# A change to a kernel

A Trainium2 kernel in Tile for eight cores. Each change is traced through the code before it is run; then its result is given, and at the end why.

## The inputs

From the reference program:

~~~python
kernel_name = 'mk_cond_seq_d2_seqx_r4_610567'
~~~

The reference program's inputs, by name, type and shape, before any split over the cores:

~~~text
x: bfloat16 [8, 256, 288]
cond_1152: bfloat16 [8, 288]
L0_cond_qkv_w: bfloat16 [288, 864]
L0_cond_qkv_b: bfloat16 [864]
L0_cond_proj_w: bfloat16 [288, 288]
L0_cond_proj_b: bfloat16 [288]
L0_cond_fc1_w: bfloat16 [288, 1152]
L0_cond_fc1_b: bfloat16 [1152]
L0_cond_fc2_w: bfloat16 [1152, 288]
L0_cond_fc2_b: bfloat16 [288]
L0_cond_ada_w: bfloat16 [288, 1728]
L0_cond_ada_b: bfloat16 [1728]
L1_cond_g1: bfloat16 [1]
L1_cond_g2: bfloat16 [1]
L1_cond_qkv_w: bfloat16 [864, 288]
L1_cond_qkv_b: bfloat16 [864]
L1_cond_qg: bfloat16 [1]
L1_cond_kg: bfloat16 [1]
L1_cond_proj_w: bfloat16 [288, 288]
L1_cond_proj_b: bfloat16 [288]
L1_cond_fc1_w: bfloat16 [1152, 288]
L1_cond_fc1_b: bfloat16 [1152]
L1_cond_fc2_w: bfloat16 [288, 1152]
L1_cond_fc2_b: bfloat16 [288]
L1_cond_ada_w: bfloat16 [1728, 288]
L1_cond_ada_b: bfloat16 [1728]
~~~

## The kernel

This version passes the check below.

~~~python
import math
from contextlib import ExitStack
import concourse.tile as tile
import concourse.bass as bass
from concourse import mybir
from concourse.masks import make_identity
from concourse.replica_groups import get_cc_xor_peer_info
dt = mybir.dt
A = mybir.ActivationFunctionType
O = mybir.AluOpType
X = mybir.AxisListType.X
BF = dt.bfloat16
F32 = dt.float32
D = 288
H = 16
DH = 18
GROUPS = [list(range(8))]
def input_shard_spec():
    b = ("core_a", "core_b", "hbm")
    return {
        "x": (b, None, None),
        "L1_cond_qkv_w": (b, None),
        "L1_cond_proj_w": (b, None),
        "L1_cond_ada_w": (b, None),
        "L1_cond_ada_b": (b,),
    }
def view(base, *dims):
    return bass.AP(tensor=base.tensor, offset=base.offset, ap=[list(base.ap[0])] + [list(d) for d in dims])
def kernel(tc, ins, outs):
    nc = tc.nc
    V, S, T, G = nc.vector, nc.scalar, nc.tensor, nc.gpsimd
    def preload(name):
        return tc.keep_in_program_order(S.preload_act_table_set(name)).ins
    KC = (96, 96, 97)
    with tc.sbuf_pool(name="cst", bufs=1) as cst, \
         tc.sbuf_pool(name="wts", bufs=1) as wts, \
         tc.sbuf_pool(name="act", bufs=1) as act, \
         tc.sbuf_pool(name="tmp", bufs=3) as tmp, \
         tc.tile_pool(name="drm", bufs=1, space=bass.MemoryType.DRAM) as drm, \
         tc.psum_pool(name="pm", bufs=2) as pm, \
         tc.psum_pool(name="pv", bufs=2) as pv:
        ident = cst.tile([128, 128], BF, name="ident")
        make_identity(nc, ident[:])
        own = cst.tile([8, 9], BF, name="own")
        dpid = V.partition_id()
        tc.keep_in_program_order(V.tensor_copy(own[:, 0:8], ident[0:8, 0:8]))
        own_ = V.tensor_copy(own[:, 8:9], ident[0:8, bass.ds(dpid, 1)])
        S.preload_act_table_set("natural_log_exp_and_others")
        def rows96(t, src, lo=0, hi=None, eng=nc.sync):
            eng.dma_start(out=t[0:96, :, lo:hi], in_=src.rearrange("(c p) d -> p c d", p=96)[:, :, lo:hi])
        def row(dst, src, eng=nc.sync):
            eng.dma_start(out=dst, in_=src[:].unsqueeze(0))
        call = cst.tile([8, D], BF, name="call")
        xbf = act.tile([128, 2, D], BF, name="xbf")
        ada0 = wts.tile([97, 3, 6 * D], BF, name="ada0")
        wqkv0 = wts.tile([97, 3, 3 * D + 16], BF, name="wqkv0")
        G.memset(wqkv0[:, :, 3 * D:], 0.0)
        nc.scalar.dma_start(out=call[:], in_=ins["cond_1152"][:, :])
        nc.sync.dma_start(out=xbf[:].rearrange("p u d -> p (u d)"), in_=ins["x"][0].rearrange("(p u) d -> p (u d)", u=2))
        rows96(ada0, ins["L0_cond_ada_w"], 0, 2 * D, nc.scalar)
        row(ada0[96:97, 2, :], ins["L0_cond_ada_b"])
        row(wqkv0[96:97, 2, 0:3 * D], ins["L0_cond_qkv_b"])
        rows96(wqkv0, ins["L0_cond_qkv_w"], 0, 3 * D)
        sa_ = wts.tile([108, 2, D], BF, name="sa_")
        nc.sync.dma_start(out=sa_[:], in_=ins["L1_cond_ada_w"].rearrange("(c p) d -> p c d", p=108))
        aT1 = wts.tile([97, 3, 216], BF, name="aT1")
        row(aT1[96:97, 2, :], ins["L1_cond_ada_b"])
        sq_ = wts.tile([108, D], BF, name="sq_")
        nc.sync.dma_start(out=sq_[:], in_=ins["L1_cond_qkv_w"][:, :])
        sp_ = wts.tile([36, D], BF, name="sp_")
        nc.sync.dma_start(out=sp_[:], in_=ins["L1_cond_proj_w"][:, :])
        pid = nc.sync.partition_id()
        s1_ = wts.tile([128, 2, D], BF, name="s1_")
        nc.sync.dma_start(out=s1_[:, 0, :], in_=ins["L1_cond_fc1_w"][bass.ds(pid * 128, 128), :])
        nc.sync.dma_start(out=s1_[:, 1, :], in_=ins["L1_cond_fc1_w"][1024:1152, :])
        s2_ = wts.tile([96, 3, 2, 128], BF, name="s2_")
        f2v = ins["L1_cond_fc2_w"].rearrange("(c p) d -> p c d", p=96)
        nc.sync.dma_start(out=s2_[:, :, 0, :], in_=f2v[:, :, bass.ds(pid * 128, 128)])
        nc.sync.dma_start(out=s2_[:, :, 1, :], in_=f2v[:, :, 1024:1152])
        wp0 = wts.tile([72, 4, D], BF, name="wp0")
        wpv = ins["L0_cond_proj_w"].rearrange("(g f u d) n -> u g f d n", g=2, f=4, u=2)
        for c in range(4):
            nc.sync.dma_start(out=wp0[:, c, :], in_=wpv[c // 2, c % 2])
        bp0 = wts.tile([1, D], BF, name="bp0")
        row(bp0[:], ins["L0_cond_proj_b"])
        rows96(ada0, ins["L0_cond_ada_w"], 2 * D, 6 * D)
        w10 = wts.tile([97, 3, 4 * D], BF, name="w10")
        rows96(w10, ins["L0_cond_fc1_w"], 0, 4 * D)
        row(w10[96:97, 2, :], ins["L0_cond_fc1_b"])
        w20 = wts.tile([128, 9, D], BF, name="w20")
        nc.sync.dma_start(out=w20[:], in_=ins["L0_cond_fc2_w"].rearrange("(c p) d -> p c d", p=128))
        b20 = wts.tile([1, D], BF, name="b20")
        row(b20[:], ins["L0_cond_fc2_b"])
        NR = 272
        wA = wts.tile([97, 8, 3, NR], BF, name="wA")
        for lo, n, nm in ((0, 108, "qkv"), (108, 128, "fc1"), (236, 36, "proj")):
            nc.sync.dma_start(out=wA[96:97, :, 2, lo:lo + n],
                              in_=ins["L1_cond_%s_b" % nm][0:8 * n].rearrange("(o r n) -> o r n", o=1, r=8))
        w18 = wts.tile([97, 3, 128], BF, name="w18")
        row(w18[96:97, 2, :], ins["L1_cond_fc1_b"][1024:1152])
        w2A = wts.tile([128, 8, D], BF, name="w2A")
        w28 = wts.tile([128, D], BF, name="w28")
        b21 = wts.tile([1, D], BF, name="b21")
        row(b21[:], ins["L1_cond_fc2_b"])
        gv = cst.tile([128, 4], BF, name="gv")
        for i, n in enumerate(("g1", "g2", "qg", "kg")):
            nc.sync.dma_start(out=gv[:, i:i + 1], in_=ins["L1_cond_" + n][:].unsqueeze(0).to_broadcast([128, 1]))
        wz = cst.tile([128, 256], BF, name="wz")
        V.memset(wz[:], 0.0)
        epst = cst.tile([128, 1], F32, name="epst")
        V.memset(epst[:], 1e-6)
        mhalf = cst.tile([128, 1], F32, name="mhalf")
        V.memset(mhalf[:], -0.5)
        ln256 = cst.tile([128, 1], F32, name="ln256")
        V.memset(ln256[:], 0.5 * math.log(65536.0))
        ones = cst.tile([96, 128], BF, name="ones")
        V.memset(ones[:], 1.0)
        ones128 = cst.tile([128, 1], BF, name="ones128")
        V.memset(ones128[:], 1.0)
        oh = cst.tile([128, H, 8], BF, name="oh")
        nb = cst.tile([128, 128], BF, name="nb")
        for j in range(4):
            r = slice(32 * j, 32 * j + 32)
            G.tensor_copy(oh[r], ident[r, 32 * j:32 * j + 8].unsqueeze(1).to_broadcast([32, H, 8]))
        G.tensor_scalar(nb[:], oh[:].rearrange("p a m -> p (a m)"), -1.0, 1e30, O.add, O.mult)
        xq = cst.tile([128, 3, 128], BF, name="xq")
        for r in (1, 2, 3):
            G.tensor_copy(xq[:, r - 1], view(ident[:, 32 * r:32 * r + 1], [-64 if r & 2 else 64, 2],
                                             [-32 if r & 1 else 32, 2], [1, 32]))
        perm = cst.tile([128, 4, 128], BF, name="perm")
        for j in range(4):
            for r in range(4):
                s = j ^ r
                G.tensor_copy(view(perm[:, j, 8 * s:8 * s + 1], [32, 4], [1, 8]),
                              view(ident[:, 32 * r:32 * r + 1], [8, 4], [1, 8]))
        def warm(n, p=None):
            p = pv.tile([128, 256], F32, name="pv") if p is None else p
            for _ in range(n):
                m = tc.keep_in_program_order(T.matmul(p[:], lhsT=wz[:, 0:128], rhs=wz[:], start=True, stop=True))
            return m.ins
        warm(10)
        scA = cst.tile([97, 3, 9], BF, name="scA")
        G.memset(scA[96:97], 1.0)
        with tc.high_priority():
            pt = pm.tile([96, 3, 9], F32, name="pm")
            for c in range(3):
                T.matmul(pt[:, c, :], lhsT=call[:, 96 * c:96 * c + 96], rhs=own[:], start=True, stop=True)
            warmed = warm(8)
            e = cst.tile([96, 3, 9], F32, name="e")
            V.tensor_scalar(e[:], pt[:], -80.0, None, O.max)
            S.activation(e[:], e[:], A.Exp, scale=-1.0)
            V.tensor_scalar(e[:], e[:], 1.0, None, O.add)
            V.reciprocal(e[:], e[:])
            V.tensor_tensor(scA[0:96], pt[:], e[:], O.mult)
        def ada_cols(w, mts, out):
            p = pm.tile([96, 18], F32, name="pm")
            for mt in mts:
                for c in range(3):
                    T.matmul(p[:, mt:mt + 1], lhsT=w[0:KC[c], c, mt * 96:(mt + 1) * 96], rhs=scA[0:KC[c], c, 8:9],
                             start=(c == 0), stop=(c == 2))
            V.tensor_copy(out[:, mts[0]:mts[-1] + 1], p[:, mts[0]:mts[-1] + 1])
        xr = act.tile([128, 2, D], F32, name="xr")
        G.tensor_copy(xr[:], xbf[:])
        def new_hT():
            hT = tmp.tile([97, 3, 256], BF, name="hT", bufs=4)
            G.memset(hT[96:97, 2, :], 1.0)
            return hT
        def norm_first(hT, onep, shift):
            pt = [pm.tile([96, 2, 256], BF, name="pm") for _ in range(2)]
            rs = tmp.tile([128, 2], F32, name="rs2")
            mv = tmp.tile([128, 2, 2], F32, name="mv2")
            for t in range(2):
                st = tmp.tile([128, 6], F32, name="st")
                V.bn_stats(st[:], xbf[:, t, :])
                V.bn_aggr(mv[:, t, :], st[:])
            S.activation(rs[:], mv[:, :, 1], A.Ln, bias=epst[:])
            S.activation(rs[:], rs[:], A.Exp, scale=-0.5)
            for t in range(2):
                xn = tmp.tile([128, D], BF, name="xn")
                V.tensor_scalar(xn[:], xbf[:, t, :], mv[:, t, 0:1], rs[:, t:t + 1], O.subtract, O.mult)
                for c in range(3):
                    T.transpose(pt[c % 2][:, c // 2, 128 * t:128 * t + 128], xn[:, c * 96:(c + 1) * 96], ident[:])
            for c in range(3):
                o = view(hT[0:96, c, 0:1], [128, 2], [8, 8], [64, 2], [1, 8])
                i = view(pt[c % 2][:, c // 2, 0:1], [128, 2], [16, 8], [8, 2], [1, 8])
                if c == 1:
                    S.activation(o, i, A.Identity, scale=onep[:, c:c + 1], bias=shift[:, c:c + 1])
                else:
                    V.tensor_scalar(o, i, onep[:, c:c + 1], shift[:, c:c + 1], O.mult, O.add)
        def norm_T(t, layer, hT, onep, shift, gain=None, act_rs=True, act_c=1):
            xn = tmp.tile([128, D], BF, name="xn")
            rs = tmp.tile([128, 1], F32, name="rs")
            mv = tmp.tile([128, 2], F32, name="mv")
            if layer == 0:
                st = tmp.tile([128, 6], F32, name="st")
                V.bn_stats(st[:], xr[:, t, :])
                V.bn_aggr(mv[:], st[:])
            else:
                sq = tmp.tile([128, D], F32, name="sq")
                S.activation(sq[:], xr[:, t, :], A.Square, accum_out=rs[:])
            yield
            if layer == 0:
                S.activation(rs[:], mv[:, 1:2], A.Ln, bias=epst[:])
                S.activation(rs[:], rs[:], A.Exp, scale=-0.5)
            elif act_rs:
                V.tensor_scalar(rs[:], rs[:], 1e-24, None, O.max)
                S.activation(rs[:], rs[:], A.Ln, scale=65536.0)
                S.activation(rs[:], rs[:], A.Exp, scale=-0.5, bias=ln256[:])
            else:
                G.tensor_scalar(rs[:], rs[:], 1e-24, None, O.max)
                G.tensor_tensor(rs[:], rs[:], mhalf[:], O.pow)
            yield
            if layer == 0:
                V.tensor_scalar(xn[:], xr[:, t, :], mv[:, 0:1], rs[:], O.subtract, O.mult)
            else:
                V.tensor_scalar(xn[:], xr[:, t, :], rs[:], gain, O.mult, O.mult)
            yield
            pt = [pm.tile([96, 2, 128], BF, name="pm") for _ in range(2)]
            for c in range(3):
                T.transpose(pt[c % 2][:, c // 2, :], xn[:, c * 96:(c + 1) * 96], ident[:])
            yield
            for c in range(3):
                o, i = hT[0:96, c, 128 * t:128 * t + 128], pt[c % 2][:, c // 2, :]
                if c == act_c:
                    S.activation(o, i, A.Identity, scale=onep[:, c:c + 1], bias=shift[:, c:c + 1])
                else:
                    V.tensor_scalar(o, i, onep[:, c:c + 1], shift[:, c:c + 1], O.mult, O.add)
            yield
        lall = cst.tile([128, 4, 16], F32, name="lall")
        def attn0(pb, hT, wp, bp, safe=False, fill=None):
            qkv = act.tile([128, 3, 4, 4, 64], BF, name="qkv0")
            fill = fill or {}
            def then(k):
                if k in fill:
                    fill[k]()
            def proj(s, ah):
                p = (pv if s == 2 else pb).tile([128, 2, 4, 64], F32, name="pv" if s == 2 else "pb")
                for a in range(2):
                    for c in range(3):
                        for jj in range(4):
                            o = s * D + (8 * ah + 4 * a + jj) * DH
                            rhs = view(hT[0:KC[c], c, 64 * jj:64 * jj + 1], [-128 if jj & 2 else 128, 2],
                                       [-64 if jj & 1 else 64, 2], [1, 64])
                            T.matmul(p[32 * jj:32 * jj + 32, a], lhsT=wqkv0[0:KC[c], c, o:o + 32], rhs=rhs,
                                     start=(c == 0), stop=(c == 2))
                return p
            def evac(cp, p, s, ah):
                cp(qkv[:, s, :, 2 * ah:2 * ah + 2, :].rearrange("p r a c -> p a r c"), p[:])
            def shift(cp, s, lo, hi):
                p = pb.tile([128, 2, 256], F32, name="pb")
                for r in range(lo, hi):
                    T.matmul(p[:, r - lo], lhsT=xq[:, r - 1], rhs=qkv[:, s, r].rearrange("p a c -> p (a c)"),
                             start=True, stop=True)
                cp(qkv[:, s, lo:hi].rearrange("p r a c -> p r (a c)"), p[:, 0:hi - lo])
            evac(V.tensor_copy, proj(1, 0), 1, 0)
            evac(S.copy, proj(1, 1), 1, 1)
            evac(V.tensor_copy, proj(0, 0), 0, 0)
            evac(S.copy, proj(0, 1), 0, 1)
            shift(V.tensor_copy, 1, 1, 3)
            shift(S.copy, 1, 3, 4)
            shift(V.tensor_copy, 0, 1, 2)
            shift(S.copy, 0, 2, 4)
            def grp(s, rows, f):
                return view(qkv[rows, s, 0, 0, f:f + 1], [8, 128])
            if safe:
                mx = tmp.tile([128, 128], BF, name="mx")
                V.memset(mx[:], 0.0)
                for f in range(8):
                    for j in range(4):
                        p = pb.tile([128, 128], F32, name="pb")
                        r = slice(32 * j, 32 * j + 8)
                        T.matmul(p[:], lhsT=oh[r].rearrange("p a m -> p (a m)"), rhs=nb[r], start=True, stop=False)
                        r = slice(32 * j, 32 * j + DH)
                        T.matmul(p[:], lhsT=grp(0, r, f), rhs=grp(1, r, f), start=False, stop=True)
                        V.tensor_reduce(mx[:, 32 * j + f:32 * j + f + 1], p[:], axis=X, op=O.max)
                pt = pm.tile([128, 128], BF, name="pm")
                T.transpose(pt[:], mx[:], ident[:])
                nmx = tmp.tile([128, 128], BF, name="nmx")
                V.tensor_scalar(nmx[:], pt[:], -1.0, None, O.mult)
            sps, pes = {}, {}
            def mask(ih, j):
                sps[ih, j] = pb.tile([128, 4, 128], F32, name="pb")
                r = slice(32 * j, 32 * j + 8)
                T.matmul(sps[ih, j][:], lhsT=oh[r].rearrange("p a m -> p (a m)"),
                         rhs=nb[r].unsqueeze(1).to_broadcast([8, 4, 128]), start=True, stop=False)
            def score(ih, js):
                for i in range(4):
                    for j in js:
                        r = slice(32 * j, 32 * j + DH)
                        T.matmul(sps[ih, j][:, i, :], lhsT=grp(1, r, 4 * ih + i), rhs=grp(0, r, 4 * ih + i),
                                 start=False, stop=(i == 3 and not safe))
                        if safe:
                            r, g = slice(32 * j, 32 * j + 8), 32 * j + 4 * ih + i
                            T.matmul(sps[ih, j][:, i, :], lhsT=ident[r, g:g + 1].to_broadcast([8, 128]), rhs=nmx[r],
                                     start=False, stop=(i == 3))
                for j in js:
                    pe = tmp.tile([128, 4, 128], BF, name="pe", bufs=8)
                    S.activation(pe[:], sps[ih, j][:], A.Exp, scale=DH ** -0.5)
                    pes[ih, j] = pe
            ve = act.tile([128, 8, 4, DH + 1], BF, name="ve")
            if safe:
                V.memset(ve[:, :, :, DH:DH + 1], 1.0)
            else:
                G.memset(ve[:, :, :, DH:DH + 1], 1.0)
            def v_T(ih):
                pt = pm.tile([128, 4, 4, 32], BF, name="pm")
                for i in range(4):
                    T.transpose(pt[:, i].rearrange("p j d -> p (j d)"), grp(2, slice(0, 128), 4 * ih + i), ident[:])
                for r in range(4):
                    rr = slice(32 * r, 32 * r + 32)
                    V.tensor_copy(
                        ve[rr, 4 * ih:4 * ih + 4, :, 0:DH],
                        view(pt[rr, 0, r, 0:1], [128, 4], [-64 if r & 2 else 64, 2], [-32 if r & 1 else 32, 2], [1, DH]))
            evac(V.tensor_copy, proj(2, 0), 2, 0)
            for j in range(4):
                mask(0, j)
            then("warm")
            score(0, range(4))
            evac(V.tensor_copy, proj(2, 1), 2, 1)
            then("gate")
            for j in (0, 1):
                mask(1, j)
            score(1, (0, 1))
            v_T(0)
            for j in (2, 3):
                mask(1, j)
            score(1, (2, 3))
            v_T(1)
            o = [pv.tile([128, 16, DH + 1], F32, name="pv") for _ in range(2)]
            at = tmp.tile([128, 2, 2, 8, DH], BF, name="at")
            def weigh(ih, j):
                for i in range(4):
                    T.matmul(o[j // 2][:, (j % 2) * 8 + ih * 4 + i, :], lhsT=pes[ih, j][:, i, :],
                             rhs=ve[:, 4 * ih + i, j, :], start=True, stop=True)
            then("warm1")
            for j in range(4):
                weigh(0, j)
            then("gate1")
            for j in range(4):
                weigh(1, j)
            ou = [o[u][:].rearrange("p (b f) d -> p b f d", b=2) for u in range(2)]
            rc = [tmp.tile([128, 2, 8, 1], F32, name="rc") for _ in range(2)]
            for u in range(2):
                V.reciprocal(rc[u][:], ou[u][:, :, :, DH:DH + 1])
            for u in range(2):
                V.tensor_tensor(at[:, :, u], ou[u][:, :, :, 0:DH], rc[u][:].to_broadcast([128, 2, 8, DH]), O.mult)
            for u in range(2):
                V.tensor_copy(lall[:, u].rearrange("p (b f o) -> p b f o", b=2, o=1), ou[u][:, :, :, DH:DH + 1])
            then("cols")
            aT = tmp.tile([72, 4, 256], BF, name="aT0")
            pt = [pm.tile([72, 4, 128], BF, name="pm") for _ in range(2)]
            for u in range(2):
                for b in range(2):
                    for c in (2 * u, 2 * u + 1):
                        T.transpose(pt[b][:, c], at[:, b, u, 4 * (c % 2):4 * (c % 2) + 4, :].rearrange("p f d -> p (f d)"),
                                    perm[:, 2 * u + b, :])
            for b in range(2):
                (V.tensor_copy if b else S.copy)(aT[:, :, 128 * b:128 * b + 128], pt[b][:])
            then("share")
            def out(t):
                p = pv.tile([128, D], F32, name="pv")
                T.matmul(p[:], lhsT=ones[0:1, :], rhs=bp[:], start=True, stop=False)
                for c in range(4):
                    T.matmul(p[:], lhsT=aT[:, c, t * 128:(t + 1) * 128], rhs=wp[:, c, :], start=False, stop=(c == 3))
                V.tensor_tensor(xr[:, t, :], xr[:, t, :], p[:], O.add)
            return out
        qn = act.tile([128, 2, 32, 32], BF, name="qn")
        V.memset(qn[:], 0.0)
        v = act.tile([128, 2, H, DH + 1], BF, name="v1")
        V.memset(v[:, :, :, DH:DH + 1], 1.0)
        def attn1(pb, hT, wp, safe=False, fill=None):
            fill = fill or {}
            def then(k):
                if k in fill:
                    fill[k]()
            qk = act.tile([128, 4, 2, 256], BF, name="qk")
            rn = tmp.tile([128, 2, 32], F32, name="rn")
            p, sq = {}, {}
            def project(t):
                p[t] = [pb.tile([128, 432], F32, name="pb") for _ in range(2)]
                for i in range(2):
                    for c in range(3):
                        T.matmul(p[t][i][:], lhsT=hT[0:KC[c], c, t * 128:(t + 1) * 128],
                                 rhs=wA[0:KC[c], 4 * i:4 * i + 4, c, 0:108], start=(c == 0), stop=(c == 2))
            def squares(t):
                sq[t] = tmp.tile([128, 576], F32, name="sqk")
                S.activation(sq[t][:, 0:432], p[t][0][:], A.Square)
                S.activation(sq[t][:, 432:576], p[t][1][:, 0:144], A.Square)
                S.copy(v[:, t, :, 0:DH], p[t][1][:, 144:432].rearrange("p (h d) -> p h d", h=H))
            def lengths(t):
                s3 = sq[t][:].rearrange("p (h d) -> p h d", d=DH)
                V.tensor_reduce(rn[:, t, 0:24], s3[:, 0:24], axis=X, op=O.add)
                V.tensor_reduce(rn[:, t, 24:32], s3[:, 24:32], axis=X, op=O.add)
                V.tensor_scalar(rn[:, t], rn[:, t], 1e-24, None, O.max)
                S.activation(rn[:, t], rn[:, t], A.Ln, scale=65536.0)
                S.activation(rn[:, t], rn[:, t], A.Exp, scale=-0.5, bias=ln256[:])
                if safe:
                    V.tensor_scalar(rn[:, t, 0:16], rn[:, t, 0:16], gs[:, 2:3], None, O.mult)
            def scale(t):
                for i, (lo, n) in enumerate(((0, 24), (24, 8))):
                    V.tensor_tensor(qn[:, t, lo:lo + n, 0:DH], p[t][i][:, 0:n * DH].rearrange("p (h d) -> p h d", d=DH),
                                    rn[:, t, lo:lo + n].unsqueeze(2).to_broadcast([128, n, DH]), O.mult)
            def qk_T(t, gs_, cp):
                pt = pm.tile([128, len(gs_), 2, 128], BF, name="pm")
                for k, g in enumerate(gs_):
                    for s in range(2):
                        T.transpose(pt[:, k, s], qn[:, t, 16 * s + 4 * g:16 * s + 4 * g + 4, :].rearrange("p h d -> p (h d)"),
                                    ident[:])
                cp(qk[:, gs_[0]:gs_[-1] + 1, :, 128 * t:128 * t + 128], pt[:])
            at = tmp.tile([128, 2, H, DH], BF, name="at")
            aT = tmp.tile([97, 3, 256], BF, name="aT")
            G.memset(aT[96:97, 2, :], 1.0)
            sps = {}
            def score(hp):
                g, j0 = hp // 2, 2 * (hp % 2)
                sp = sps[hp] = ps.tile([128, 2, 2, 256], F32, name="ps")
                for kt in range(2):
                    for j in (j0, j0 + 1):
                        r = slice(32 * j, 32 * j + DH)
                        T.matmul(sp[:, j - j0, kt, :], lhsT=qk[r, g, 1, kt * 128:(kt + 1) * 128], rhs=qk[r, g, 0, :],
                                 start=True, stop=not safe)
                        if safe:
                            rm = slice(32 * j, 32 * j + 4)
                            T.matmul(sp[:, j - j0, kt, :], lhsT=ident[rm, 32 * j + g:32 * j + g + 1].to_broadcast([4, 128]),
                                     rhs=nmx[rm].rearrange("p t q -> p (t q)"), start=False, stop=True)
            project(0)
            then("wait0")
            yield
            squares(0)
            lengths(0)
            yield
            scale(0)
            project(1)
            squares(1)
            lengths(1)
            qk_T(0, (0, 1), S.copy)
            qk_T(0, (2, 3), S.copy)
            scale(1)
            then("wait1")
            yield
            for g in range(4):
                qk_T(1, (g,), V.tensor_copy)
                if g == 0 and not safe:
                    heads = ExitStack()
                    ps = heads.enter_context(tc.psum_pool(name="ps", bufs=2, reuse_waits="tile"))
                    score(0)
            if safe:
                mx = tmp.tile([128, 2, 128], BF, name="mx1")
                V.memset(mx[:], 0.0)
                for h in range(H):
                    r = slice(32 * (h % 4), 32 * (h % 4) + DH)
                    for t in range(2):
                        pp = pv.tile([128, 256], F32, name="pv")
                        T.matmul(pp[:], lhsT=qk[r, h // 4, 0, t * 128:(t + 1) * 128], rhs=qk[r, h // 4, 1, :],
                                 start=True, stop=True)
                        V.tensor_reduce(mx[:, t, 32 * (h % 4) + h // 4:32 * (h % 4) + h // 4 + 1], pp[:], axis=X, op=O.max)
                pt = pm.tile([128, 2, 128], BF, name="pm")
                for t in range(2):
                    T.transpose(pt[:, t], mx[:, t], ident[:])
                nmx = tmp.tile([128, 2, 128], BF, name="nmx1")
                V.tensor_scalar(nmx[:], pt[:], -1.0, None, O.mult)
            if safe:
                heads = ExitStack()
                ps = heads.enter_context(tc.psum_pool(name="ps", bufs=2))
                score(0)
            def at_T(c):
                pt = pm.tile([96, 256], BF, name="pm")
                for t in range(2):
                    T.transpose(pt[:, 128 * t:128 * t + 128], at[:, t].rearrange("p h d -> p (h d)")[:, c * 96:(c + 1) * 96], ident[:])
                V.tensor_copy(aT[0:96, c, :], pt[:])
            score(1)
            for hp in range(8):
                if 2 * hp in (0, 8, 14):
                    lo, n = 2 * hp, {0: 8, 8: 6, 14: 2}[2 * hp]
                    o = pv.tile([128, 2, n, DH + 1], F32, name="pv")
                pe = tmp.tile([128, 2, 2, 256], BF, name="pe1")
                if safe:
                    S.activation(pe[:], sps[hp][:], A.Exp)
                else:
                    S.activation(pe[:], sps[hp][:], A.Exp, scale=gs[:, 2:3])
                if hp < 6:
                    score(hp + 2)
                for j in range(2):
                    h = 2 * hp + j
                    for t in range(2):
                        for kt in range(2):
                            T.matmul(o[:, t, h - lo, :], lhsT=pe[:, j, kt, t * 128:(t + 1) * 128], rhs=v[:, kt, h, :],
                                     start=(kt == 0), stop=(kt == 1))
                then("head%d" % hp)
                if hp in (3, 6, 7):
                    rc = tmp.tile([128, 2, n, 1], F32, name="rc%d" % n)
                    V.reciprocal(rc[:], o[:, :, :, DH:DH + 1])
                    V.tensor_tensor(at[:, :, lo:lo + n], o[:, :, :, 0:DH], rc[:].to_broadcast([128, 2, n, DH]), O.mult)
                    V.tensor_copy(lall[:, 2 + lo // 8].rearrange("p (t h o) -> p t h o", t=2, o=1)[:, :, lo % 8:lo % 8 + n],
                                  o[:, :, :, DH:DH + 1])
                if hp == 4:
                    at_T(0)
            at_T(1)
            at_T(2)
            heads.close()
            for t in range(2):
                pp = pv.tile([128, D], F32, name="pv")
                for c in range(3):
                    T.matmul(pp[:], lhsT=aT[0:KC[c], c, t * 128:(t + 1) * 128], rhs=wp[0:KC[c], :, c, :],
                             start=(c == 0), stop=(c == 2))
                V.tensor_tensor(xr[:, t, :], xr[:, t, :], pp[:], O.add)
            yield
        def mlp(pb, t, hT, w1, w2, b2, func, out):
            m = tmp.tile([128, 9, 128], BF, name="m")
            for q in range(3):
                n = 4 if q < 2 else 1
                p = pb.tile([128, 4, 128], F32, name="pb")
                for i in range(n):
                    for c in range(3):
                        T.matmul(p[:, i, :], lhsT=w1(4 * q + i, c), rhs=hT[0:KC[c], c, t * 128:(t + 1) * 128],
                                 start=(c == 0), stop=(c == 2))
                S.activation(m[:, 4 * q:4 * q + n, :], p[:, 0:n, :], func)
                yield
            po = pv.tile([128, D], F32, name="pv")
            T.matmul(po[:], lhsT=ones[0:1, :], rhs=b2[:], start=True, stop=False)
            for q in range(3):
                for c in range(4 * q, min(4 * q + 4, 9)):
                    T.matmul(po[:], lhsT=m[:, c, :], rhs=w2(c), start=False, stop=(c == 8))
                yield
            V.tensor_tensor(out[:, t, :], xr[:, t, :], po[:], O.add)
            yield
        acol0 = act.tile([96, 18], F32, name="acol0")
        onep0 = act.tile([96, 6], F32, name="onep0")
        with tc.high_priority():
            with tc.issue_after(warmed):
                ada_cols(ada0, range(0, 6), acol0)
            V.tensor_scalar(onep0[:, 0:3], acol0[:, 3:6], 1.0, None, O.add)
        hT = new_hT()
        with tc.issue_after(own_.ins):
            norm_first(hT, onep0[:, 0:3], acol0[:, 0:3])
        g0 = [act.tile([128, D], BF, name="g0_%d" % i) for i in range(2)]
        wp0g = wts.tile([72, 4, D], BF, name="wp0g")
        bp0g = wts.tile([1, D], BF, name="bp0g")
        w20g = wts.tile([128, 9, D], BF, name="w20g")
        b20g = wts.tile([1, D], BF, name="b20g")
        def gate0(p, i):
            for c in range(3):
                T.matmul(p[:], lhsT=scA[0:KC[c], c, 8:9].to_broadcast([KC[c], 128]),
                         rhs=ada0[0:KC[c], c, (9 * i + 6) * 96:(9 * i + 6) * 96 + D], start=(c == 0), stop=(c == 2))
            (S.copy if i else V.tensor_copy)(g0[i][:], p[:])
        def fold0a():
            gate0(pm.tile([128, D], F32, name="pm"), 0)
            G.tensor_tensor(wp0g[:], wp0[:], g0[0][0:72].unsqueeze(1).to_broadcast([72, 4, D]), O.mult)
            G.tensor_tensor(bp0g[:], bp0[:], g0[0][0:1], O.mult)
        def fold0b(pb):
            gate0(pb.tile([128, D], F32, name="pb"), 1)
            G.tensor_tensor(w20g[:], w20[:], g0[1][:].unsqueeze(1).to_broadcast([128, 9, D]), O.mult)
            G.tensor_tensor(b20g[:], b20[:], g0[1][0:1], O.mult)
        def cols0(pb):
            p = pb.tile([96, 18], F32, name="pb")
            for mt in range(9, 15):
                for c in range(3):
                    T.matmul(p[:, mt:mt + 1], lhsT=ada0[0:KC[c], c, mt * 96:(mt + 1) * 96], rhs=scA[0:KC[c], c, 8:9],
                             start=(c == 0), stop=(c == 2))
            yield
            V.tensor_copy(acol0[:, 9:15], p[:, 9:15])
            V.tensor_scalar(onep0[:, 3:6], acol0[:, 12:15], 1.0, None, O.add)
            yield
        myA = wts.tile([96, 3, NR], BF, name="myA")
        my2 = wts.tile([128, D], BF, name="my2")
        a1 = act.tile([8, 216], F32, name="a1")
        a1d = drm.tile([8, 216], F32, name="a1d")
        acol1 = act.tile([96, 18], F32, name="acol1")
        onep1 = act.tile([96, 6], F32, name="onep1")
        gs = cst.tile([128, 3], F32, name="gs")
        def share1(pb):
            G.tensor_scalar(gs[:, 0:2], gv[:, 0:2], math.sqrt(D), None, O.mult)
            G.tensor_tensor(gs[:, 2:3], gv[:, 2:3], gv[:, 3:4], O.mult)
            G.tensor_scalar(gs[:, 2:3], gs[:, 2:3], math.sqrt(DH), None, O.mult)
            for c in range(3):
                pt = pb.tile([96, 2, 108], BF, name="pb")
                for i in range(2):
                    T.transpose(pt[:, i, :], sa_[:, i, 96 * c:96 * c + 96], ident[0:108, 0:108])
                S.copy(aT1[0:96, c, :], pt[:].rearrange("p i n -> p (i n)"))
        def share1a(pb):
            p = pb.tile([8, 216], F32, name="pb")
            for c in range(3):
                T.matmul(p[:], lhsT=scA[0:KC[c], c, 0:8], rhs=aT1[0:KC[c], c, :], start=(c == 0), stop=(c == 2))
            S.copy(a1[:], p[:])
        def share1b(pb, cs):
            for c in cs:
                pt = pb.tile([96, NR], BF, name="pb")
                f = slice(96 * c, 96 * c + 96)
                T.transpose(pt[:, 0:108], sq_[:, f], ident[0:108, 0:108])
                T.transpose(pt[:, 108:236], s1_[:, 0, f], ident[:])
                T.transpose(pt[:, 236:272], sp_[:, f], ident[0:36, 0:36])
                S.copy(myA[:, c, :], pt[:])
        def share1c():
            pt = pm.tile([128, 2, D], BF, name="pm")
            for i in range(2):
                for c in range(3):
                    T.transpose(pt[:, i, 96 * c:96 * c + 96], s2_[:, c, i, :], ident[0:96, 0:96])
            V.tensor_copy(my2[:], pt[:, 0, :])
            V.tensor_copy(w28[:], pt[:, 1, :])
        def share1d():
            pt = pm.tile([96, 3, 128], BF, name="pm")
            for c in range(3):
                T.transpose(pt[:, c, :], s1_[:, 1, 96 * c:96 * c + 96], ident[:])
            V.tensor_copy(w18[0:96], pt[:])
        def exchange(out, mine, **pattern):
            with tc.collective(replica_groups=GROUPS, shared_outs=[out], sems=1) as cc:
                (recv,) = cc.sems
                cc.wait_inc(recv, cc.remote_dma_broadcast_einops(out, mine, remote_sem=recv, **pattern), acquire=[out])
        wp1g = wts.tile([97, 8, 3, 36], BF, name="wp1g")
        w21g = wts.tile([128, 9, D], BF, name="w21g")
        b21g = wts.tile([1, D], BF, name="b21g")
        g1t = [act.tile([128, D], BF, name="g1_%d" % i) for i in range(2)]
        def fold1():
            nc.sync.dma_start(out=acol1[:], in_=a1d[:].rearrange("r f -> (r f)").rearrange("(v p) -> p v", p=96))
            V.tensor_scalar(onep1[:].rearrange("p (i v) -> p i v", i=2),
                            acol1[:].rearrange("p (i v) -> p i v", i=2)[:, :, 3:6], 1.0, None, O.add)
        thb = act.tile([96, 2, 3], BF, name="thb")
        def tanh1():
            S.activation(thb[:], acol1[:].rearrange("p (i v) -> p i v", i=2)[:, :, 6:9], A.Tanh)
        def gate1(i):
            p = pm.tile([128, D], F32, name="pm")
            for c in range(3):
                T.matmul(p[:, 96 * c:96 * c + 96], lhsT=thb[:, i, c:c + 1].to_broadcast([96, 128]), rhs=ident[0:96, 0:96],
                         start=True, stop=True)
            V.tensor_copy(g1t[i][:], p[:])
        def fold1b():
            gr = g1t[0][:].rearrange("p (r n) -> p r n", r=8)
            G.tensor_tensor(wp1g[0:96], wA[0:96, :, :, 236:272], gr[0:96].unsqueeze(2).to_broadcast([96, 8, 3, 36]), O.mult)
            G.tensor_tensor(wp1g[96:97, :, 2], wA[96:97, :, 2, 236:272], gr[96:97], O.mult)
            G.tensor_tensor(w21g[:, 0:8], w2A[:], g1t[1][:].unsqueeze(1).to_broadcast([128, 8, D]), O.mult)
            G.tensor_tensor(w21g[:, 8], w28[:], g1t[1][:], O.mult)
            G.tensor_tensor(b21g[:], b21[:], g1t[1][0:1], O.mult)
        xo = act.tile([128, 2, D], BF, name="xo")
        def mlp0(pb, t, hT):
            return mlp(pb, t, hT, lambda i, c: w10[0:KC[c], c, 128 * i:128 * i + 128], lambda c: w20g[:, c, :], b20g, A.Gelu, xr)
        def mlp1(pb, t, hT):
            return mlp(pb, t, hT, lambda i, c: (wA[0:KC[c], i, c, 108:236] if i < 8 else w18[0:KC[c], c, :]),
                lambda c: w21g[:, c, :], b21g, A.Gelu_apprx_tanh, xo)
        def norm0b(t, hT):
            return norm_T(t, 0, hT, onep0[:, 3:6], acol0[:, 9:12], act_c=None)
        def norm1(t, hT, i, act_rs=True, act_c=1):
            return norm_T(t, 1, hT, onep1[:, 3 * i:3 * i + 3], acol1[:, 9 * i:9 * i + 3], gs[:, i:i + 1], act_rs, act_c)
        def step(*gens, n=1):
            for _ in range(n):
                for g in gens:
                    next(g)
        PE, ACT, DVE = mybir.EngineType.PE, mybir.EngineType.Activation, mybir.EngineType.DVE
        okl = act.tile([128, 64], F32, name="okl")
        okb = act.tile([128, 64], BF, name="okb")
        okn = act.tile([1, 1], F32, name="okn")
        oka = act.tile([1, 8, 1], F32, name="oka")
        oki = act.tile([1, 1], dt.int32, name="oki")
        def count():
            lf = lall[:].rearrange("p t h -> p (t h)")
            G.tensor_scalar(okl[:], lf, 1e-30, None, O.is_ge)
            G.tensor_scalar(okb[:], lf, 1e36, None, O.is_le)
            G.tensor_tensor(okb[:], okb[:], okl[:], O.mult)
            p = pm.tile([1, 64], F32, name="pm")
            T.matmul(p[:], lhsT=ones128[:], rhs=okb[:], start=True, stop=True)
            V.tensor_reduce(okn[:], p[:], axis=X, op=O.add)
            exchange(oka[:], okn[:], repeat="R p f -> S p R f")
        every = [act.tile([128, 8, D], BF, name="every%d" % t) for t in range(2)]
        for t in range(2):
            G.memset(every[t][:], 0.0)
        def warm_pm(n):
            return lambda: warm(n, pm.tile([128, 256], F32, name="pm"))
        h0, h1, h2 = new_hT(), new_hT(), new_hT()
        first = ExitStack()
        first.enter_context(tc.manual_schedule(engines={PE, ACT, DVE}))
        banks = ExitStack()
        pb = banks.enter_context(tc.psum_pool(name="pb", bufs=4))
        cols = cols0(pb)
        out = attn0(pb, hT, wp0g, bp0g, False, {
            "warm": warm_pm(3), "warm1": lambda: warm(3), "gate": fold0a, "gate1": lambda: fold0b(pb),
            "cols": lambda: step(cols, n=2), "share": lambda: (share1(pb), warm(3))})
        out(0)
        n0, n1 = norm0b(0, h0), norm0b(1, h0)
        step(n0, n=2)
        out(1)
        share1a(pb)
        exchange(a1d[:], a1[:], rearrange="R S f -> S R f")
        warm(3)
        share1b(pb, (0,))
        warm(2)
        step(n0, n1, n0, n1)
        preload("gelu_and_others")
        share1b(pb, (1,))
        warm(2)
        step(n0, n1)
        share1b(pb, (2,))
        step(n1, n1)
        m0, m1 = mlp0(pb, 0, h0), mlp0(pb, 1, h0)
        step(m0, n=3)
        fold1()
        exchange(wA[0:96].rearrange("p r c n -> p r (c n)"), myA[:].rearrange("p c n -> p (c n)"), repeat="R p f -> S p R f")
        step(m0, n=4)
        n0, n1 = norm1(0, h1, 0, False), norm1(1, h1, 0)
        step(m1)
        step(n0, n=2)
        step(m1, n=2)
        tanh1()
        preload("natural_log_exp_and_others")
        step(n0)
        step(m1, n=3)
        step(n0)
        step(m1)
        step(n0)
        a1_ = attn1(pb, h1, wp1g, False, {
            "wait0": lambda: warm(5), "wait1": lambda: warm(14),
            "head0": lambda: (share1c(), exchange(w2A[:], my2[:], repeat="R p f -> S p R f")),
            "head1": lambda: gate1(0), "head2": lambda: (gate1(1), share1d()), "head3": lambda: (fold1b(), warm_pm(3)()),
            **{"head%d" % i: warm_pm(3) for i in range(4, 7)}})
        step(n1)
        step(a1_)
        step(n1, n=2)
        step(n1)
        step(a1_)
        step(n1)
        step(a1_)
        banks.close()
        step(a1_)
        banks = ExitStack()
        pb = banks.enter_context(tc.psum_pool(name="pb", bufs=4))
        n0, n1 = norm1(0, h2, 1, act_c=None), norm1(1, h2, 1, act_c=None)
        warm(8)
        step(n0, n1, n0, n1)
        preload("gelu_apprx_tanh_and_others")
        step(n0, n1)
        step(n0, n0)
        warm(2)
        step(n1, n1)
        count()
        m0, m1 = mlp1(pb, 0, h2), mlp1(pb, 1, h2)
        step(m0, n=3)
        step(m0)
        step(m1)
        step(m0, n=2)
        step(m1, n=2)
        step(m0)
        step(m1, n=4)
        V.tensor_reduce(oki[:], oka[:, :, 0], axis=X, op=O.min)
        banks.close()
        first.close()
        ov = outs[0].rearrange("r (p u) d -> u p r d", u=2)
        def store(t):
            (nc.scalar if t else nc.sync).dma_start(out=ov[t][:, 1:8], in_=every[t][:, 1:8])
        def gather():
            for t in range(2):
                (nc.scalar if t else nc.sync).dma_start(out=ov[t][:, 0], in_=xo[:, t, :])
            with tc.collective(replica_groups=GROUPS, shared_outs=[every[0][:], every[1][:]], sems=2) as cc:
                for arm in tc.SwitchCoreId([mybir.EngineType.Pool], n=128):
                    r = arm.logical % 8
                    if r:
                        to = get_cc_xor_peer_info(arm.logical, r, node_id_4=arm.node_id_4)
                        for t in range(2):
                            cc.remote_dma(every[t][:, r, :], xo[:, t, :], remote_sem=cc.sems[t], pid=to.peer_pid,
                                          routing_id=to.peer_routing_id, dma_engine_mask=to.peer_dma_mask)
                    else:
                        cc.wait_entry_barrier(synchronizes=[every[0][:], every[1][:]])
                        n = sum(get_cc_xor_peer_info(arm.logical + k, k, node_id_4=arm.node_id_4).peer_dma_mask.bit_count()
                                for k in range(1, 8))
                        for t in range(2):
                            cc.wait_inc(cc.sems[t], n, acquire=[every[t][:]])
            for t in range(2):
                store(t)
        def gather_again():
            with tc.collective(replica_groups=GROUPS, shared_outs=[every[0][:], every[1][:]], sems=1) as cc:
                (recv,) = cc.sems
                n = sum(cc.remote_dma_broadcast_einops(every[t][:], xo[:, t, :], remote_sem=recv, repeat="R p f -> S p R f")
                        for t in range(2))
                cc.wait_inc(recv, n, acquire=[every[0][:], every[1][:]])
            for t in range(2):
                (nc.scalar if t else nc.sync).dma_start(out=ov[t][:, 0], in_=xo[:, t, :])
                store(t)
        gather()
        okv = nc.values_load(oki[:])
        with tc.If(okv < 128 * 64):
            V.tensor_copy(xr[:], xbf[:])
            h0, h1, h2, h3 = (new_hT() for _ in range(4))
            norm_first(h0, onep0[:, 0:3], acol0[:, 0:3])
            with tc.psum_pool(name="pb", bufs=4) as pb:
                out = attn0(pb, h0, wp0g, bp0g, True)
                for t in range(2):
                    out(t)
                    step(norm0b(t, h1), n=5)
                    step(mlp0(pb, t, h1), n=7)
                    step(norm1(t, h2, 0), n=5)
                again = attn1(pb, h2, wp1g, True)
                step(again, n=3)
            step(again)
            with tc.psum_pool(name="pb", bufs=4) as pb:
                for t in range(2):
                    step(norm1(t, h3, 1), n=5)
                    step(mlp1(pb, t, h3), n=7)
            gather_again()
~~~

## The check

Each version is built for the chip and then run in the instruction-level simulator with its race detector on. The run must end, and the outputs must be finite and agree with the reference within bounds. A version can fail by a data race, a semaphore race, a deadlock, NaN or inf, wrong values, a read of memory that it has not written, or a refusal by the build. The simulator fills memory that was never written with NaN and refuses most reads of bytes that still belong to an earlier tile. Tile gives a tile its slot at its first write; tiles of one tag take their slots in the order in which the code first writes them, while other ready work may be reordered; a deadlock over slots is found when the kernel is built.

## Change 1, to the kernel above

~~~diff
--- before.py
+++ after.py
@@ -215,12 +215,17 @@
             else:
                 V.tensor_scalar(xn[:], xr[:, t, :], rs[:], gain, O.mult, O.mult)
             yield
-            pt = [pm.tile([96, 2, 128], BF, name="pm") for _ in range(2)]
+            if act_c is None:
+                pt = pm.tile([96, 3, 128], BF, name="pm")
+                pc = [pt[:, c, :] for c in range(3)]
+            else:
+                pt = [pm.tile([96, 2, 128], BF, name="pm") for _ in range(2)]
+                pc = [pt[c == act_c][:, c // 2, :] for c in range(3)]
             for c in range(3):
-                T.transpose(pt[c % 2][:, c // 2, :], xn[:, c * 96:(c + 1) * 96], ident[:])
+                T.transpose(pc[c], xn[:, c * 96:(c + 1) * 96], ident[:])
             yield
             for c in range(3):
-                o, i = hT[0:96, c, 128 * t:128 * t + 128], pt[c % 2][:, c // 2, :]
+                o, i = hT[0:96, c, 128 * t:128 * t + 128], pc[c]
                 if c == act_c:
                     S.activation(o, i, A.Identity, scale=onep[:, c:c + 1], bias=shift[:, c:c + 1])
                 else:
@@ -424,15 +429,15 @@
                             T.matmul(sp[:, j - j0, kt, :], lhsT=ident[rm, 32 * j + g:32 * j + g + 1].to_broadcast([4, 128]),
                                      rhs=nmx[rm].rearrange("p t q -> p (t q)"), start=False, stop=True)
             project(0)
-            then("wait0")
             yield
             squares(0)
+            yield
             lengths(0)
-            yield
             scale(0)
             project(1)
             squares(1)
             lengths(1)
+            then("wait0")
             qk_T(0, (0, 1), S.copy)
             qk_T(0, (2, 3), S.copy)
             scale(1)
@@ -444,6 +449,8 @@
                     heads = ExitStack()
                     ps = heads.enter_context(tc.psum_pool(name="ps", bufs=2, reuse_waits="tile"))
                     score(0)
+                    score(1)
+            then("wait2")
             if safe:
                 mx = tmp.tile([128, 2, 128], BF, name="mx1")
                 V.memset(mx[:], 0.0)
@@ -463,12 +470,12 @@
                 heads = ExitStack()
                 ps = heads.enter_context(tc.psum_pool(name="ps", bufs=2))
                 score(0)
+                score(1)
             def at_T(c):
                 pt = pm.tile([96, 256], BF, name="pm")
                 for t in range(2):
                     T.transpose(pt[:, 128 * t:128 * t + 128], at[:, t].rearrange("p h d -> p (h d)")[:, c * 96:(c + 1) * 96], ident[:])
                 V.tensor_copy(aT[0:96, c, :], pt[:])
-            score(1)
             for hp in range(8):
                 if 2 * hp in (0, 8, 14):
                     lo, n = 2 * hp, {0: 8, 8: 6, 14: 2}[2 * hp]
@@ -582,14 +589,15 @@
             for c in range(3):
                 T.matmul(p[:], lhsT=scA[0:KC[c], c, 0:8], rhs=aT1[0:KC[c], c, :], start=(c == 0), stop=(c == 2))
             S.copy(a1[:], p[:])
-        def share1b(pb, cs):
-            for c in cs:
-                pt = pb.tile([96, NR], BF, name="pb")
-                f = slice(96 * c, 96 * c + 96)
-                T.transpose(pt[:, 0:108], sq_[:, f], ident[0:108, 0:108])
-                T.transpose(pt[:, 108:236], s1_[:, 0, f], ident[:])
-                T.transpose(pt[:, 236:272], sp_[:, f], ident[0:36, 0:36])
-                S.copy(myA[:, c, :], pt[:])
+        def share1b(pb, c):
+            pt = pb.tile([96, NR], BF, name="pb")
+            f = slice(96 * c, 96 * c + 96)
+            T.transpose(pt[:, 0:108], sq_[:, f], ident[0:108, 0:108])
+            T.transpose(pt[:, 108:236], s1_[:, 0, f], ident[:])
+            T.transpose(pt[:, 236:272], sp_[:, f], ident[0:36, 0:36])
+            yield
+            S.copy(myA[:, c, :], pt[:])
+            yield
         def share1c():
             pt = pm.tile([128, 2, D], BF, name="pm")
             for i in range(2):
@@ -680,17 +688,22 @@
         share1a(pb)
         exchange(a1d[:], a1[:], rearrange="R S f -> S R f")
         warm(3)
-        share1b(pb, (0,))
+        step(share1b(pb, 0), n=2)
         warm(2)
         step(n0, n1, n0, n1)
         preload("gelu_and_others")
-        share1b(pb, (1,))
+        b1, b2 = share1b(pb, 1), share1b(pb, 2)
+        step(b1)
         warm(2)
         step(n0, n1)
-        share1b(pb, (2,))
-        step(n1, n1)
+        step(b2)
         m0, m1 = mlp0(pb, 0, h0), mlp0(pb, 1, h0)
-        step(m0, n=3)
+        step(m0)
+        step(n1)
+        step(m0)
+        step(n1)
+        step(m0)
+        step(b1, b2)
         fold1()
         exchange(wA[0:96].rearrange("p r c n -> p r (c n)"), myA[:].rearrange("p c n -> p (c n)"), repeat="R p f -> S p R f")
         step(m0, n=4)
@@ -704,34 +717,40 @@
         step(m1, n=3)
         step(n0)
         step(m1)
+        warm(6)
         step(n0)
         a1_ = attn1(pb, h1, wp1g, False, {
-            "wait0": lambda: warm(5), "wait1": lambda: warm(14),
-            "head0": lambda: (share1c(), exchange(w2A[:], my2[:], repeat="R p f -> S p R f")),
-            "head1": lambda: gate1(0), "head2": lambda: (gate1(1), share1d()), "head3": lambda: (fold1b(), warm_pm(3)()),
-            **{"head%d" % i: warm_pm(3) for i in range(4, 7)}})
+            "wait0": lambda: warm(6), "wait1": lambda: warm(12), "wait2": lambda: warm(5),
+            "head0": lambda: (share1c(), exchange(w2A[:], my2[:], repeat="R p f -> S p R f"), warm_pm(3)()),
+            "head1": lambda: (gate1(0), warm_pm(3)()), "head2": lambda: (gate1(1), share1d(), warm_pm(2)()),
+            "head3": lambda: (fold1b(), warm_pm(3)()), **{"head%d" % i: warm_pm(3) for i in range(4, 8)}})
         step(n1)
         step(a1_)
         step(n1, n=2)
-        step(n1)
         step(a1_)
-        step(n1)
+        step(n1, n=2)
         step(a1_)
         banks.close()
         step(a1_)
         banks = ExitStack()
         pb = banks.enter_context(tc.psum_pool(name="pb", bufs=4))
         n0, n1 = norm1(0, h2, 1, act_c=None), norm1(1, h2, 1, act_c=None)
-        warm(8)
-        step(n0, n1, n0, n1)
+        warm(14)
+        step(n0, n=2)
+        step(n1)
+        step(n0)
+        step(n1)
         preload("gelu_apprx_tanh_and_others")
-        step(n0, n1)
-        step(n0, n0)
-        warm(2)
-        step(n1, n1)
+        step(n0)
+        warm(4)
+        step(n0)
+        step(n1)
+        m0, m1 = mlp1(pb, 0, h2), mlp1(pb, 1, h2)
+        step(m0)
+        step(n1, n=2)
+        step(m0)
         count()
-        m0, m1 = mlp1(pb, 0, h2), mlp1(pb, 1, h2)
-        step(m0, n=3)
+        step(m0)
         step(m0)
         step(m1)
         step(m0, n=2)
~~~

### Trace

1. The hunks, in order.
 - `norm_T`: with `act_c is None`, one `pm` tile `[96, 3, 128]` replaces two `[96, 2, 128]`; otherwise the two-tile form is indexed through `pc`.
 - `attn1` top: the yield moves from after `lengths(0)` to after `squares(0)`; `wait0` (a `pv` warm) moves behind `lengths(1)`.
 - `attn1` loop: `score(1)` moves into `g == 0` behind `score(0)`; a new `wait2` hook follows. The safe branch also gets `score(1)` next to `score(0)`; the common `score(1)` goes.
 - `share1b` becomes a generator with one `pb` tile per `c`.
 - Main sequence, first part: `b1`, `b2` each hold a `pb` tile across three `m0` steps, interleaved with `n1`.
 - Main sequence, attention: new warm counts and `pm` warms, `head7` included, and `n1` steps regrouped.
 - Tail: `n0`, `n1`, `m0` and `count()` reordered.

2. `norm_T` indices. For `act_c == 1`, `pt[c == act_c][:, c // 2, :]` gives c=0 tile 0 place 0, c=1 tile 1 place 0, c=2 tile 0 place 1. A bool is a legal list index, and this equals the old `c % 2` map. With None, the tile holds 3·128·2 = 768 bytes, inside one 2 KiB bank. Could ACT and DVE meet in one bank? With None every evacuation is `V.tensor_scalar`, since `c == act_c` is never true; with 1, ACT reads tile 1 and DVE tile 0. PE writes precede the reads in the text, and within one PSUM tile Tile serializes any same-bank pair of two engines. Transposes of 2-byte elements write pairs as whole words, by the Trainium skill's PSUM page; 128 unit-step columns starting at 0, 256 and 512 bytes keep each pair aligned. Closed.

3. Yield counts in `attn1`. The first yield follows `project(0)`, the second `squares(0)`, the third `wait1`, and the fourth is the end. The count before the head loop stays three, so `step(a1_)` three times, `banks.close()`, `step(a1_)` still puts the `ps` opening behind the close of `pb`. That matters: `ps` tiles are 2·2·256·4 = 4 KiB, two slots are four banks, and pm 2 + pv 2 + ps 4 = 8. The safe branch does `step(again, n=3)` inside `pb`, then `step(again)` outside. Closed.

4. `n1` before `project(1)`. After the change: `step(n1)` is 1, `n=2` makes 3, the second `n=2` makes 5. The fifth step writes `hT[0:96, c, 128:256]`, and the third `step(a1_)`, which issues `project(1)`, comes after it. `project(0)` needs n0's fifth step: n0 has 2, then 3, 4 and, after `warm(6)`, 5, all before `a1_`. Its two `pm` tiles are held over `warm(6)`, but that warm writes a `pv` tile, so no slot is missing. Closed.

5. `score(1)` early. It reads `qk` group `hp // 2 = 0`, rows of j = 2, 3. `qk_T(0, (0, 1), S.copy)` writes group 0 for t=0, and `qk_T(1, (0,), V.tensor_copy)` for t=1, both before it in the text. The second `ps` slot lies over former `pb` banks; could a `pb` reader come later on an in-order engine? The last readers of `p[1]` are `squares(1)` and `scale(1)`, both before the third yield. DVE then reaches the group-0 copy without needing the scores, so PE can go on. In the loop, `score(hp + 2)` for hp=0 allocates a third `ps` tile after `S.activation(pe[:], sps[0][:]...)`, as two slots require; hp=5 makes the last, `score(7)`. In the safe branch `nmx` is written before `score(0)` and `score(1)`. Closed.

6. Warm tiles. `wait0`, `wait1` and `wait2` write `pv`; `o` of head 0 is first written after `wait2`. A warm tile has no reader, so its slot frees when its own matmuls end. At the heads, `o` holds `pv` and the new warms use `pm`. In `head2`: `gate1(1)`, `share1d()` and the warm make three `pm` tiles on two slots. The first is freed by `V.tensor_copy(g1t[i][:], p[:])`, issued before the third is written; no PE instruction behind the warm is needed for that copy. `head7` exists, because the loop calls `then("head%d" % hp)` up to 7. Its `pm` warm precedes `at_T(1)`, which needs only a free slot. Closed.

7. `share1b` steps. `step(share1b(pb, 0), n=2)` runs transposes, yield, copy, yield: two yields, no StopIteration. `b1` and `b2` get two steps each. `S.copy(myA[:, c, :], pt[:])` for c=1, 2 falls in `step(b1, b2)`, before `exchange(wA[0:96]..., myA...)`. All three columns are written before the send.

8. Do the held `pb` tiles deadlock? There are four slots. `b1` and `b2` hold two. `m0` q=0 takes the third, q=1 the fourth. q=2 is a fifth tile, written by PE before the `S.copy` of `b1` and `b2`. ACT order is Gelu q0, Gelu q1, Gelu q2, copy b1, copy b2. If the fifth tile had to take the slot of `b1` by rotation, Gelu q2 would wait on PE, PE on copy b1, and copy b1 stands behind Gelu q2: a cycle. Slots, however, are given from a free pool when a tile is first written, and a slot returns when its accessors are done. Gelu q0 is the only reader of q0's tile and is ahead of everything for q2, so q2 takes q0's slot. Earlier `pb` tiles (`cols0`, `share1`, `share1a`, `share1b` 0) have their copies issued before `b1`. No cycle under free-pool slots; this is the narrowest spot of the change.

9. `m0` interleaved with `n1`. Before, n0 has 2+2+1 = 5 steps, so `h0[:, :, 0:128]` is complete before `step(m0)`. `n1` has 2, 3, then 4 and 5 between the `m0` steps; `m1` reads columns 128:256 later. The activation set is preloaded after the Ln and Exp of n1 (step 2); later ACT work there is copies and Gelu. `m0` makes 3 + 4 = 7 steps, matching the seven yields of `mlp`.

10. Tail. n0 has 2, n1 1, n0 3, n1 2, then `preload("gelu_apprx_tanh_and_others")`: both Ln/Exp pairs are before it. n0 4, `warm(4)` on `pv`, n0 5, n1 3. Then `m0` step 1 reads `h2` columns 0:128, already written. n1 4 and 5 write columns 128:256 before `step(m1)`. `m0` counts 1, 2, 3 (after `count()`), 4, then 6 and 7; `m1` 1, 3, 7. All end at seven.

11. `count()` behind two `m0` steps. Its PE matmul waits on GpSimd's `okb`, which depends on `lall` from finished attention work, not on later PE work. One `pm` tile is needed; n1's was released by its fifth step. `oka` is still read by `V.tensor_reduce(oki...)` after all of it, and the collectives keep their order on every core. Closed.

12. Weighing. Every index, yield count, producer and activation set closes. The riskiest access is the fifth `pb` tile, `m0` q=2, while `b1` and `b2` are held; `S.activation(m[:, 4 * q:4 * q + n, :], p[:, 0:n, :], func)` of q=0 frees a slot for it in time. The remaining risk is a slot deadlock, should slots rotate. The forecast is a pass.

Verdict before the run: it passes the check (chance of passing: 83 in 100).

### Result

The version passed the check.

## Why change 1 passed

A near version read memory that it had not written, or went out of bounds:

~~~text
concourse.bass_interp.WorkerFailure: Worker process crashed during simulation: 1 (exit code 1), 2 (exit code 1), 3 (exit code 1), 5 (exit code 1), 6 (exit code 1), 7 (exit code 1), 8 (exit code 1)
Worker 1 raised RuntimeError: Attempt to read data for sbuf tensor hT_342 (id: 81) accessed memory that's uninitialized
(The other workers' errors are in this exception's `raised`, and on stderr.)
~~~

From that version to this one:

~~~diff
--- before.py
+++ after.py
@@ -438,4 +438,5 @@
             squares(1)
             lengths(1)
+            then("wait0")
             qk_T(0, (0, 1), S.copy)
             qk_T(0, (2, 3), S.copy)
@@ -450,4 +451,5 @@
                     score(0)
                     score(1)
+            then("wait2")
             if safe:
                 mx = tmp.tile([128, 2, 128], BF, name="mx1")
@@ -698,9 +700,9 @@
         m0, m1 = mlp0(pb, 0, h0), mlp0(pb, 1, h0)
         step(m0)
-        step(b1, b2)
         step(n1)
         step(m0)
         step(n1)
         step(m0)
+        step(b1, b2)
         fold1()
         exchange(wA[0:96].rearrange("p r c n -> p r (c n)"), myA[:].rearrange("p c n -> p (c n)"), repeat="R p f -> S p R f")
@@ -716,7 +718,8 @@
         step(n0)
         step(m1)
+        warm(6)
         step(n0)
         a1_ = attn1(pb, h1, wp1g, False, {
-            "wait1": lambda: warm(12),
+            "wait0": lambda: warm(6), "wait1": lambda: warm(12), "wait2": lambda: warm(5),
             "head0": lambda: (share1c(), exchange(w2A[:], my2[:], repeat="R p f -> S p R f"), warm_pm(3)()),
             "head1": lambda: (gate1(0), warm_pm(3)()), "head2": lambda: (gate1(1), share1d(), warm_pm(2)()),
@@ -726,5 +729,5 @@
         step(n1, n=2)
         step(a1_)
-        step(n1)
+        step(n1, n=2)
         step(a1_)
         banks.close()
~~~

The place most easily broken is the step count between `norm_T` and `attn1`. The second half of `h1` is written by the last stage of `n1`, and `project(1)` reads it.

In this version `n1` is stepped once, then `n=2`, then `step(n1, n=2)`: five stages. The fifth writes `hT[0:96, c, 128 * t:128 * t + 128]` for t=1. The next `step(a1_)` resumes after `squares(0)` and issues `project(1)`, whose `lhsT=hT[0:KC[c], c, t * 128:(t + 1) * 128]` takes columns 128 to 255.

The near version has `step(n1)` at that place, so only four stages ran: the transposes were issued, the copies into `h1` were not. Rows 0 to 95 of those columns were unwritten when `project(1)` was traced. Its message, an uninitialized read of `hT_342`, fits exactly this. The message names no instruction, but of the lines that differ only `step(n1, n=2)` adds a write to an `hT` tile, and that tile is `h1`. Tile orders a read only behind writes issued before it.

Moving the yield did not create the need. In the kernel before the change `project(1)` also came with the third `step(a1_)`, after `n1` had been stepped five times; the near version lost one of these steps when they were regrouped.

The later `step(b1, b2)` and the added warms do not touch `h1`.

On a chip. No chip run of this version is shown, and a pass in the simulator leaves that open.

The trace in hindsight. The forecast was right. Step 4 decided it, by counting five `n1` stages before `project(1)`. Step 8's free-pool argument rests partly on the builder's slot choice; the pass settles that the held `b1` and `b2` tiles cause no cycle.

To carry over. When yields move inside one generator and its caller's step counts change with them, count for every consumer how many stages of the producing generator have run before the consuming matmul is issued.
